# A change to a kernel

A Trainium2 kernel in raw Bass. Each change is traced through the code before it is run; then its result is given, and at the end why.

## The inputs

The reference program's inputs, by name, type and shape:

~~~text
L0_attn_x: float32 [8, 1024, 256]
L0_attn_W_in: float32 [256, 1024]
L0_attn_W_conv: float32 [512, 3]
L0_attn_W_x: float32 [512, 48]
L0_attn_W_dt: float32 [16, 512]
L0_attn_b_dt: float32 [512]
L0_attn_A_log: float32 [512, 16]
L0_attn_D_param: float32 [512]
L0_attn_W_out: float32 [512, 256]
L0_ffn_router_w: float32 [8, 256]
L0_ffn_wg: float32 [8, 256, 1024]
L0_ffn_wu: float32 [8, 256, 1024]
L0_ffn_wd: float32 [8, 1024, 256]
~~~

## The kernel

This version passes the check below. Parts that the changes do not touch are left out, as marked.

~~~python
from contextlib import ExitStack
import concourse.bass as bass
from concourse import mybir
F32 = mybir.dt.float32
F32R = mybir.dt.float32r
BF16 = mybir.dt.bfloat16
F16 = mybir.dt.float16
I32 = mybir.dt.int32
U32 = mybir.dt.uint32
U16 = mybir.dt.uint16
ACT = mybir.ActivationFunctionType
ALU = mybir.AluOpType
AX = mybir.AxisListType
P = 128
BATCH, SEQ, DM = 8, 1024, 256
TOK = BATCH * SEQ
DI, NST, RANK = 512, 16, 16
XD = RANK + 2 * NST
CL = 512
CHUNKS = TOK // CL
DT = DI // P
LT = CL // P
KD = DM // P
TILES = TOK // P
TG, TI = 4, TOK // P // 4
EPS = 1e-5
HIGH_BITS = -1 << 12
EXP_AND_LOG = "natural_log_exp_and_others"
NE, FF = 8, 1024
CAP = max(1, int(1.25 * TOK / NE))
LB = 2
N_TAPS = 3
GATE = [f"r{t}" for t in range(DT)]
FRONT = ["xd", "ud0", "ud1", "cT"] + [f"d{t}" for t in range(DT)]
RAW = [f"u{t}" for t in range(DT)]
# ... lines 36 to 45 stand in the diff
           "lg": (0, 57, 57, 61, 62)}
READ_AT = {"r0": 3, "r1": 5, "C0": 4, "C1": 11, "r2": 9, "r3": 14, "xd": 25, "cT": 27, "u0": 37, "d0": 29, "d1": 34,
           "d2": 37, "d3": 40, "u1": 45, "ud0": 48, "u2": 54, "xt0": 52, "xt1": 54, "ud1": 57, "u3": 63, "lg": 63}
BEFORE_TURN = ('C0', 'cT', 'd0', 'o1', 'r0', 'r3', 'u3', 'ud0', 'ud1')
O_BLOCKS = ((2, 3), (0, 1))
SLOTS = NST * DT
SUM_LATE_AT = 24
SEED_AT, ACC_READ_AT = (7, 9), (7, 9)
SILU_AT, EXP_AT, LN_AT, NORM_AT, GATE_AT = 19, (42, 46), (49, 50), (40, 44, 45, 47), {5: 1, 6: 0}
SMALL_AT, ADD_AT, DU_AT = 9, 15, 15
DBU = [n % 3 for n in range(NST - 1)] + [1]
DBU_BACK = [next(k for k in range(1, NST) if DBU[(n - k) % NST] == DBU[n]) for n in range(NST)]
CARRY_ORDER = [n - DBU_BACK[n] for n in range(3, NST)] + [(n - DBU_BACK[n]) % NST for n in range(3)]
CARRY_HELD = NST - 2
FIRST_DECAY_AT = 59
BG = 2
GROUPS = NST // BG
LEAD_FILLS = 12
LEAD_READS = 0
FIRST = [f"v{t}" for t in range(DT)]
FIRST_FILL_AT = {"v0": (0, 0, 0, 0, 0, 0, 2), "v1": (1, 0, 0, 0, 1, 2, 3), "v2": (0, 2, 2, 3, 3, 4, 5), "v3": (1, 5,
                 6, 6, 8, 8, 9), "r0": (0, 6, 11), "r1": (0, 11, 13), "r2": (1, 12, 14), "r3": (0, 16, 16), "xd":
                 (0, 20, 21, 22, 24), "u0": (1, 21, 22, 24, 27, 27, 28), "cT": (0, 28), "d0": (1, 32), "d1": (0,
                 32), "d2": (1, 33), "u1": (1, 38, 38, 40, 41, 42, 46), "d3": (0, 35), "ud0": (0, 46), "u2": (1, 46,
                 49, 50, 52, 52, 54), "ud1": (0, 51), "u3": (0, 55, 56, 59, 60, 61, 62)}
FIRST_READ_AT = {"r0": 12, "r1": 15, "r2": 16, "r3": 18, "xd": 27, "cT": 30, "u0": 31, "d0": 33, "d1": 35, "d2": 37,
                 "u1": 48, "d3": 39, "ud0": 51, "u2": 62, "ud1": 54, "u3": 63, "v0": 3, "v1": 4, "v2": 6, "v3": 13}
FIRST_SILU_AT, FIRST_EXP_AT, FIRST_LN_AT = 20, (42, 44), (47, 48)
class Stage:
    def __init__(self, c, parity, main, front, raw, close):
        self.c, self.parity, self.other = c, parity, 1 - parity
        self.main, self.front, self.raw, self.close = main, front, raw, close
        self.last = close and not main
        first = isinstance(c, int) and c == 0
        fill_at = {**FILL_AT, **FIRST_FILL_AT} if first else FILL_AT
        self.fill_at = dict(sorted(fill_at.items(), key=lambda x: x[1][1]))
        self.read_at = {**READ_AT, **FIRST_READ_AT} if first else READ_AT
        self.silu_at = FIRST_SILU_AT if first else SILU_AT
        self.exp_at, self.ln_at = (FIRST_EXP_AT, FIRST_LN_AT) if first else (EXP_AT, LN_AT)
        self.soft_order = sorted(self.exp_at + self.ln_at)
        self.fills = [n for n in self.fill_at if n in GATE and main or n in FRONT and front or n in RAW and raw
                      or n in (CLOSE_LAST if self.last else CLOSE) and close or n in FIRST]
    def base(self):
        first = LEAD_FILLS + len(FIRST) + len(GATE) + len(FRONT) + len(RAW)
        if not isinstance(self.c, int) or 1 <= self.c < CHUNKS - 1:
            return self.c * len(FILL_AT) + (first - len(FILL_AT))
        if self.c < 1:
            return LEAD_FILLS
        last = first + len(FILL_AT) * (CHUNKS - 2) - len(RAW)
        return last + (len(GATE) + len(CLOSE) if self.c == CHUNKS else 0)
    def nth_full(self, name):
        return self.base() + sorted(self.fills, key=lambda x: (self.fill_at[x][-1], x not in BEFORE_TURN)).index(name)
    def base_read(self):
        k = len(VECTOR_READ)
        if not isinstance(self.c, int):
            first = LEAD_READS + len(FIRST) + len(GATE) + len(FRONT) + len(RAW)
            return self.c * (len(FILL_AT) - k) + (first - len(FILL_AT) + k)
        return self.base() - (LEAD_FILLS - LEAD_READS) - max(0, self.c - 1) * k
    def nth_read(self, name):
        read = [x for x in self.fills if x not in VECTOR_READ]
        return self.base_read() + sorted(read, key=lambda x: self.read_at[x]).index(name)
    def wait_bank(self, pe, name, ring_read, rows_summed, scanned):
        same = [x for x in self.fills if self.fill_at[x][0] == self.fill_at[name][0]]
        k = same.index(name)
        if k and same[k - 1] in VECTOR_READ:
            pe.wait_ge(rows_summed, self.c * LT - (LB if same[k - 1] == "o0" else 0))
        else:
            wait_over(pe, ring_read, self.nth_read(same[k - 1]) + 1 if k else self.base_read())
        late = [x for x in same if self.fill_at[x][1] > EARLY_SLOT]
        if self.main and self.fill_at[name][0] == EARLY_BANK and late and name == late[0]:
            pe.wait_ge(scanned, self.c * SLOTS + EARLY_SLOT + 1)
    def early_bank_free(self):
        used = [x for x in self.fills if self.fill_at[x][0] == EARLY_BANK and x in self.read_at
                and self.read_at[x] <= EARLY_AT]
        return self.nth_read(max(used, key=lambda x: self.read_at[x])) + 1 if used else self.base_read()
    def da_bank_free(self, slot):
        return self.c * SLOTS + slot - (3 if slot == EARLY_SLOT + 2 else 1)
    def state_before(self, n, back):
        if n >= back:
            return (self.c * NST + (n - back), n - back, self.parity) if self.main else None
        before_ran = self.close
        return (self.c * NST + (n - back), n - back + NST, self.other) if before_ran else None
def over_chunks(eng, emit):
    emit(Stage(0, 0, True, True, True, False))
    for c in range(1, CHUNKS - 3):
        emit(Stage(c, c % 2, True, True, True, True))
    emit(Stage(CHUNKS - 3, 1, True, True, True, True))
    emit(Stage(CHUNKS - 2, 0, True, True, False, True))
    emit(Stage(CHUNKS - 1, 1, True, False, False, True))
    emit(Stage(CHUNKS, 0, False, False, False, True))
def wait_over(eng, semaphore, value):
    if not isinstance(value, int) or value > 0:
        eng.wait_ge(semaphore, value)
def attention(nc, a, dram, k, logits, ident):
    with ExitStack() as ctx:
        def sb(name, shape, dt=F32):
            return ctx.enter_context(nc.sbuf_tensor(name, shape, dt))
        def sem(name):
            return ctx.enter_context(nc.semaphore(name))
        w_u = sb("w_u", [P, N_TAPS, KD, DI])
# ... lines 146 to 220 left out
        ring_full = sem("ring_full")
        ring_read = sem("ring_read")
# ... lines 223 to 230 left out
        da_ready = sem("da_ready")
# ... lines 232 to 270 left out
        LEAD = ["e0", "e1", "e2", "e3", "xd", "ud0", "d0", "d1", "d2", "d3", "cT", "ud1"]
        acc_flat = [acc[:].rearrange("p t q -> p (t q)") for acc in acc_bank]
        lead_bank = {"e0": acc_flat[0], "e1": acc_flat[1], "e2": hd_bank, "e3": w2_bank, "xd": gen_bank[0],
                     "ud0": gen_bank[1], "d0": da_bank[0], "d1": da_bank[1], "d2": acc_flat[0], "d3": acc_flat[1],
                     "cT": hd_bank, "ud1": w2_bank}
# ... lines 276 to 282 left out
        def _(sp):
# ... lines 284 to 305 left out
            def chunk(s):
# ... lines 307 to 315 left out
                if s.main and s.front:
                    r3_full, next_column = value(s.nth_full("r3") + 1), value(c * HALF_PADDED + (HALF_PADDED + 1 + parity))
                if s.front:
                    xd_read = value(s.nth_read("xd") + 1)
# ... lines 320 to 446 left out
        def _(act):
# ... lines 448 to 460 left out
            act.wait_ge(a_step, 1)
            nc.scalar.activation(a_neg[:], a_exp[:], ACT.Copy, scale=-1.0).then_inc(a_step, 1)
            act.wait_ge(ring_full, LEAD.index("ud0") + 1)
            nc.scalar.activation(yacc[0][:, 0, :], lead_bank["ud0"][:], ACT.Copy).then_inc(lead_evicted, 1)
            for h in range(2):
                half = slice(h * (DT // 2), (h + 1) * (DT // 2))
                for t in range(h * (DT // 2), (h + 1) * (DT // 2)):
                    act.wait_ge(lead_relu, t + 1)
                    nc.scalar.activation(tmp[:, t, :], lead_bank[f"d{t}"][:], ACT.Abs, bias=b_dt[:, t:t + 1]
                                         ).then_inc(lead_abs, 1)
                act.wait_ge(lead_abs, (h + 1) * (DT // 2))
                nc.scalar.activation(tmp[:, half, :], tmp[:, half, :], ACT.Exp, scale=-1.0).then_inc(soft_step, 1)
                act.wait_ge(soft_step, 2 * h + 1)
                nc.scalar.activation(tmp[:, half, :], tmp[:, half, :], ACT.Ln, bias=1.0).then_inc(soft_step, 1)
            act.wait_ge(ring_full, LEAD.index("ud1") + 1)
            nc.scalar.activation(yacc[0][:, 1, :], lead_bank["ud1"][:], ACT.Copy).then_inc(lead_evicted, 1)
            act.wait_ge(a_step, 2)
            def read_fill(s, name):
                c, other = s.c, s.other
                bank = gen_bank[s.fill_at[name][0]]
                act.wait_ge(ring_full, s.nth_full(name) + 1)
                what, j = name.rstrip("0123"), int(name[-1]) if name[-1].isdigit() else 0
                if what in ("u", "v"):
                    if j == 0:
                        act.wait_ge(u_ready, c + 2 if what == "u" else 1)
                    last = nc.scalar.activation(u_raw[:, j, :], bank[:], ACT.Copy)
                elif what == "r":
                    if j == 0:
                        act.wait_ge(delta_ready, c + 1)
                    last = nc.scalar.activation(tmp[:, j, :], bank[:], ACT.Copy)
                elif what == "xd":
                    act.wait_ge(b_stored, c * 16 + 16)
                    last = nc.scalar.activation(xdT[:], bank[0:XD, :], ACT.Copy)
                elif what == "ud":
                    last = nc.scalar.activation(yacc[other][:, j, :], bank[:], ACT.Copy)
                elif what == "cT":
                    if s.close:
                        act.wait_ge(summed, c * (NST * LB))
                        act.wait_ge(scaled, c * (NST * LB))
                    last = nc.scalar.activation(c_tok[other][:], bank[:, 0:LT * XD].rearrange(
                        "p (l n) -> p l n", l=LT), ACT.Copy)
                elif what == "d":
                    if j == 0:
                        act.wait_ge(gate_ready, c + 1)
                    nc.scalar.activation(tmp[:, j, :], bank[:], ACT.Abs, bias=b_dt[:, j:j + 1])
                    last = nc.scalar.activation(delta[other][:, j, :], bank[:], ACT.Relu, bias=b_dt[:, j:j + 1])
                elif what == "C":
                    last = nc.scalar.activation(yT[:, :, j * P:(j + 1) * P], bank[:].rearrange(
                        "p (t q) -> p t q", t=DT), ACT.Copy)
                elif what == "xt":
                    last = nc.scalar.activation(x1T[:, j, :], bank[:], ACT.Copy)
                else:
                    dst = logits[:, bass.ds((c - 1) * (LT * NE), LT * NE)]
                    last = nc.scalar.activation(dst, bank[:, 0:LT * NE], ACT.Copy)
                last.then_inc(ring_read, 1)
            def scale_state(state, i):
                index, n, parity = state
                act.wait_ge(w2_ready, index * LB + (i + 1))
                if not isinstance(index, int) or index >= 2:
                    act.wait_ge(acc_added, index * LB + (i - 3))
                nc.scalar.activation(hTC[(2 * n + i) % 4][:], w2_bank[:], ACT.Copy,
                                     scale=c_tok[parity][:, LB + i, RANK + NST + n:RANK + NST + n + 1]
                                     ).then_inc(scaled, 1)
            def chunk(s):
                c, parity, other = s.c, s.parity, s.other
                for slot in range(SLOTS):
                    n, t = slot // DT, slot % DT
                    if s.main:
                        if slot == 0:
                            act.wait_ge(delta_ready, c + 1)
                        if slot != EARLY_SLOT:
# ... lines 532 to 545 stand in the diff
                        nc.scalar.activation(yT[:, :, (LB + i) * P:(LB + i + 1) * P], acc_bank[i][:], ACT.Copy
                                             ).then_inc(acc_read, 1)
                    for name in s.fills:
                        if s.read_at.get(name) == slot:
                            read_fill(s, name)
                    if s.last and slot == READ_AT["C1"]:
                        act.wait_ge(top_shifted, 1)
                        nc.scalar.activation(tops["exps"], tops["shifted"], ACT.Exp).then_inc(top_exp, 1)
                    if slot == EARLY_AT and s.main:
                        en, et = EARLY_SLOT // DT, EARLY_SLOT % DT
                        wait_over(act, ring_read, s.early_bank_free())
                        nc.scalar.activation(gen_bank[EARLY_BANK][:], delta[parity][:, et, :], ACT.Exp,
                                             scale=a_neg[:, et, en:en + 1]).then_inc(da_ready, 1)
                    if slot == s.silu_at and s.main:
                        act.wait_ge(ring_read, s.nth_read("r3") + 1)
                        if s.front:
                            act.wait_ge(du_ready, c + 1)
                            act.wait_ge(seeded, c * LB + LB)
                            nc.scalar.activation(u[:], u_raw[:], ACT.Silu).then_inc(u_ready, 1)
                        wait_over(act, gated, c * 2)
                        nc.scalar.activation(gate[:], tmp[:], ACT.Silu).then_inc(gate_ready, 1)
                        nc.scalar.preload_act_table_set(EXP_AND_LOG)
                    if slot in s.exp_at and s.front:
                        h = s.exp_at.index(slot)
                        if h == 0:
                            act.wait_ge(ring_read, s.nth_read("d3") + 1)
                        half = slice(h * (DT // 2), (h + 1) * (DT // 2))
                        nc.scalar.activation(tmp[:, half, :], tmp[:, half, :], ACT.Exp, scale=-1.0
                                             ).then_inc(soft_step, 1)
                    if slot in s.ln_at and s.front:
                        h = s.ln_at.index(slot)
                        act.wait_ge(soft_step, c * 4 + (5 + s.soft_order.index(s.exp_at[h])))
                        half = slice(h * (DT // 2), (h + 1) * (DT // 2))
                        nc.scalar.activation(tmp[:, half, :], tmp[:, half, :], ACT.Ln, bias=1.0
                                             ).then_inc(soft_step, 1)
                    if slot == FIRST_DECAY_AT and s.front and parity == 0:
                        act.wait_ge(first_scaled, c // 2 + 1)
                        nc.scalar.activation(first_da[:], first_arg[:], ACT.Exp).then_inc(first_decay, 1)
                    if slot in NORM_AT and s.close and not s.last:
                        l = NORM_AT.index(slot)
                        if l == 0:
                            act.wait_ge(shift_ready, c)
                            wait_over(act, x1_stored, c * 32 - 32)
                        nc.scalar.activation(x1[:, l, :], resid[:, l, :], ACT.Identity, bias=shift[:, l:l + 1],
                                             scale=rstd[:, l:l + 1]).then_inc(x1_ready, 1)
            def close_last(h):
                first = O_BLOCKS[h][0]
                act.wait_ge(shift_ready, CHUNKS - 1 + h + 1)
                if h == 0:
                    act.wait_ge(x1_stored, (CHUNKS - 1) * 32)
                for l in O_BLOCKS[h]:
                    nc.scalar.activation(x1[:, l, :], resid[:, l, :], ACT.Identity, bias=shift[:, l:l + 1],
                                         scale=rstd[:, l:l + 1]).then_inc(x1_ready, 1)
                act.wait_ge(closing_turned, h + 1)
                nc.scalar.activation(x1T[:, :, first * P:(first + LB) * P], da_bank[h][:].rearrange(
                    "p (k q) -> p k q", k=KD), ACT.Copy).then_inc(closing_copied, 1)
            over_chunks(act, chunk)
            for h in range(len(O_BLOCKS)):
                close_last(h)
            act.wait_ge(closing_routed, 1)
            nc.scalar.activation(logits[:, (CHUNKS - 1) * LT * NE:CHUNKS * LT * NE], w2_bank[:, 0:LT * NE], ACT.Copy
                                 ).then_inc(ring_read, 1)
        @block.vector
        def _(dve):
            dve.wait_ge(consts_set, N_CONSTS)
            nc.vector.tensor_scalar(group_rest[:], distance[:].rearrange("p e i -> p (e i)"), -TI, None,
                                    ALU.bitwise_and).then_inc(table_step, 1)
            nc.vector.tensor_scalar(behind[:], order[:], float(P), None, ALU.is_gt).then_inc(table_step, 1)
            dve.wait_ge(table_step, 1)
            nc.vector.tensor_scalar(k["same_rows"][:], group_rest[:], 0.0, None, ALU.is_equal).then_inc(table_step, 1)
            nc.vector.tensor_scalar(k["same_expert"][:], group_rest[:], 0.0, None, ALU.is_equal).then_inc(table_step, 1)
            dve.wait_ge(table_step, 3)
            nc.vector.tensor_tensor(k["earlier"][:], k["same_rows"][:], behind[:], ALU.mult).then_inc(table_step, 1)
# ... lines 619 to 639 left out
            dve.wait_ge(ring_full, LEAD.index("xd") + 1)
            nc.vector.tensor_copy(xdT[:], lead_bank["xd"][0:XD, :]).then_inc(lead_copied, 1)
# ... lines 642 to 645 left out
            dve.wait_ge(ring_full, LEAD.index("cT") + 1)
            nc.vector.tensor_copy(c_tok[0][:], lead_bank["cT"][:, 0:LT * XD].rearrange("p (l n) -> p l n", l=LT)
# ... lines 648 to 665 left out
            def add_state(s, state, l):
                index, n, parity = state
                dve.wait_ge(hd_ready, index * LB + (l + 1))
                if n == 0 and index == 0:
                    dve.wait_ge(lead_evicted, DT + 2)
                    dve.wait_ge(lead_copied, 2)
                elif n == 0:
                    dve.wait_ge(ring_read, s.base_read())
                else:
                    dve.wait_ge(summed, index * LB + (l - 1))
                nc.vector.scalar_tensor_tensor(
                    out=yacc[parity][:, l, :], in0=hd_bank[:],
                    scalar=c_tok[parity][:, l, RANK + NST + n:RANK + NST + n + 1],
                    in1=yacc[parity][:, l, :], op0=ALU.mult, op1=ALU.add).then_inc(summed, 1)
            def sum_rows(s, name):
                c = s.c
                dve.wait_ge(rows_loaded, c * 16)
                dve.wait_ge(ring_full, s.nth_full(name) + 1)
                wait_over(dve, x1_ready, c * LT - LT)
                for l in O_BLOCKS[int(name[1])]:
                    nc.vector.tensor_tensor(resid[:, l, :], gen_bank[s.fill_at[name][0]][:, l % 2 * DM:(l % 2 + 1) * DM],
                                            x_rows[:, l, :], ALU.add).then_inc(rows_summed, 1)
            def measure_rows(s, name):
                dve.wait_ge(rows_summed, s.c * LT - (LB if name == "o0" else 0))
                for l in O_BLOCKS[int(name[1])]:
                    nc.vector.bn_stats(stats[:, l, :], resid[:, l, :]).then_inc(rows_measured, 1)
            def aggregate_rows(s, name):
                for l in O_BLOCKS[int(name[1])]:
                    nc.vector.bn_aggr(mean_var[:, l, :], stats[:, l, :]).then_inc(moments_ready, 1)
            chain = [0]
            def link(*several):
                for ins in several:
                    chain[0] += 1
                    ins.then_inc(top_step, 1)
                dve.wait_ge(top_step, chain[0])
            def close_last(s):
                v, c = nc.vector, s.c
                scores = logits[:, 0:EARLY * NE].rearrange("p (t e) -> p t e", e=NE)
                dve.wait_ge(ring_read, Stage(CHUNKS - 1, 1, True, False, False, True).nth_read("lg") + 1)
                link(v.tensor_reduce(tops["row_max"], scores, AX.X, ALU.max))
                v.tensor_tensor(tops["shifted"], scores, tops["row_max"].to_broadcast([P, EARLY, NE]), ALU.subtract
                                ).then_inc(top_shifted, 1)
                dve.wait_ge(gate_ready, c)
                dve.wait_ge(acc_read, c * LB)
                late = slice(LB * P, LT * P)
                v.tensor_tensor(yT[:, :, late], yT[:, :, late], gate[:, :, late], ALU.mult).then_inc(gated, 1)
                dve.wait_ge(ring_read, s.nth_read("C1") + 1)
                early = slice(0, LB * P)
                v.tensor_tensor(yT[:, :, early], yT[:, :, early], gate[:, :, early], ALU.mult).then_inc(gated, 1)
                first_choice(v, link, tops, EARLY, k["first_wins"][:], scores)
                sum_rows(s, "o0")
                measure_rows(s, "o0")
                dve.wait_ge(rows_measured, c * LT - LB)
                dve.wait_ge(shift_ready, c - 1)
                aggregate_rows(s, "o0")
                dve.wait_ge(top_exp, 1)
                left_over(v, link, tops)
                sum_rows(s, "o1")
                measure_rows(s, "o1")
                dve.wait_ge(rows_measured, c * LT)
                aggregate_rows(s, "o1")
                second_choice(v, link, tops, EARLY, k["first_wins"][:])
                link(v.tensor_tensor(k["fw"][:, :, :, 0:TI - 1].rearrange("p g e i -> p i g e"),
                                     by_group(tops["equal"]), by_group(tops["key"]), ALU.add))
            def chunk(s):
                c, parity = s.c, s.parity
                for slot in range(SLOTS):
                    n, t = slot // DT, slot % DT
                    if s.main:
                        dve.wait_ge(da_ready, c * 64 + DA_ORDER.index(slot) + 1)
                        if t == 0:
                            if parity == 0:
                                dve.wait_ge(dbu_ready, c * NST + n + 1)
                            else:
                                dve.wait_ge(folded, (c - 1) // 2 * NST + n + 1)
                            done = n - DBU_BACK[n]
                            if done >= 0 or s.close:
                                dve.wait_ge(w2_ready, c * (NST * LB) + LB * done + LB)
                            if done >= 0 and parity == 0:
                                dve.wait_ge(carried, c * (NST // 2) + CARRY_ORDER.index(done) + 1)
                            if done < 0 and parity == 1:
                                dve.wait_ge(carried, c * (NST // 2) + (CARRY_ORDER.index(done + NST) + 1 - NST // 2))
# ... lines 748 to 755 stand in the diff
                        if s.close and not s.last:
                            sum_rows(s, "o0")
                            measure_rows(s, "o0")
                        if s.main:
                            add_state(s, s.state_before(n, 1), 1)
                        if s.close and not s.last:
                            dve.wait_ge(rows_measured, c * LT - LB)
                            wait_over(dve, shift_ready, c - 1)
                            aggregate_rows(s, "o0")
                    if slot == SUM_LATE_AT and s.close and not s.last:
                        sum_rows(s, "o1")
                        measure_rows(s, "o1")
                    if slot == SUM_LATE_AT + 1 and s.close and not s.last:
                        dve.wait_ge(rows_measured, c * LT)
                        aggregate_rows(s, "o1")
            over_chunks(dve, chunk)
            close_last(Stage(CHUNKS, 0, False, False, False, True))
        @block.tensor
        def _(pe):
            pe.wait_ge(xt_loaded, 16)
            pe.wait_ge(w_loaded, 16)
            for t in range(DT):
                for k in range(KD):
                    last = nc.tensor.matmul(lead_bank[f"e{t}"][:], w_staging[:, k, t * P:(t + 1) * P],
                                            xT[:, k, N_TAPS - 1:N_TAPS - 1 + CL], start=k == 0, stop=k == KD - 1)
                last.then_inc(ring_full, 1)
            pe.wait_ge(weights_in, N_WEIGHTS * 16)
            for t in range(DT):
                if t < DT - 1:
                    pe.wait_ge(lead_u, t + 1)
                else:
                    pe.wait_ge(u_ready, 1)
                last = nc.tensor.matmul(lead_bank["xd"][0:XD, :], w_x[:, t, :], u[:, t, :], start=t == 0, stop=t == DT - 1)
            last.then_inc(ring_full, 1)
            pe.wait_ge(diag_ready, DT)
            def lead_ud(j):
                for t in range(DT):
                    last = nc.tensor.matmul(lead_bank[f"ud{j}"][:, t * P:(t + 1) * P], u[:, t, j * P:(j + 1) * P],
                                            diag_d[:, t, :], start=True, stop=True)
                last.then_inc(ring_full, 1)
            lead_ud(0)
            pe.wait_ge(lead_copied, 1)
            for t in range(DT):
                nc.tensor.matmul(lead_bank[f"d{t}"][:], w_dt[:, t * P:(t + 1) * P], xdT[0:RANK, :], start=True, stop=True
                                 ).then_inc(ring_full, 1)
            for l in range(LT):
                last = nc.tensor.matmul(lead_bank["cT"][:, l * XD:(l + 1) * XD], xdT[:, l * P:(l + 1) * P],
                                        ident[0:XD, 0:XD], start=True, stop=True)
            last.then_inc(ring_full, 1)
            lead_ud(1)
            pe.wait_ge(late_in, N_LATE * 16)
            pe.wait_ge(taps_ready, N_TAPS)
            def fill(s, name, part):
                c, other = s.c, s.other
                bank = gen_bank[s.fill_at[name][0]]
                parts = len(s.fill_at[name]) - 1
                if part == 0:
                    s.wait_bank(pe, name, ring_read, rows_summed, scanned)
                what, j = name.rstrip("0123"), int(name[-1]) if name[-1].isdigit() else 0
                if what in ("u", "v"):
                    if j == 0 and part == 0:
                        pe.wait_ge(xt_loaded, c * 16 + 48 if what == "u" else 32)
                    if name == "v1" and part == 0:
                        pe.wait_ge(lead_evicted, DT + 1)
                    tap, k = part // KD, part % KD
                    last = nc.tensor.matmul(bank[:], w_u[:, tap, k, j * P:(j + 1) * P], xT[:, k, tap:tap + CL],
                                            start=part == 0, stop=part == parts - 1)
                elif what == "r":
                    if j == 0 and part == 0:
                        pe.wait_ge(xr_loaded, c * 16 + 16)
                    last = nc.tensor.matmul(bank[:], w_r[:, part, j * P:(j + 1) * P], xT_r[:, part, :], start=part == 0,
                                            stop=part == KD - 1)
                elif what == "xd":
# ... lines 829 to 832 left out
                elif what == "cT":
                    pe.wait_ge(ring_read, s.nth_read("xd") + 1)
                    for l in range(LT):
                        last = nc.tensor.matmul(bank[:, l * XD:(l + 1) * XD], xdT[:, l * P:(l + 1) * P],
                                                ident[0:XD, 0:XD], start=True, stop=True)
                elif what == "d":
                    last = nc.tensor.matmul(bank[:], w_dt[:, j * P:(j + 1) * P], xdT[0:RANK, :], start=True, stop=True)
                elif what == "ud":
                    for t in range(DT):
                        last = nc.tensor.matmul(bank[:, t * P:(t + 1) * P], u[:, t, j * P:(j + 1) * P],
                                                diag_d[:, t, :], start=True, stop=True)
                elif what == "C":
                    pe.wait_ge(summed, c * (NST * LB) + (j - 1))
                    for t in range(DT):
                        last = nc.tensor.transpose(bank[:, t * P:(t + 1) * P], yacc[other][:, j, t * P:(t + 1) * P],
                                                   ident[:])
                elif what == "o":
                    if part == 0:
                        pe.wait_ge(gated, c * 2 + (j - 1))
                    for l, t in [(l, t) for l in O_BLOCKS[j] for t in range(DT)][2 * part:2 * part + 2]:
                        last = nc.tensor.matmul(bank[:, l % 2 * DM:(l % 2 + 1) * DM], yT[:, t, l * P:(l + 1) * P],
                                                w_out[:, t, :], start=t == 0, stop=t == DT - 1)
                elif what == "xt":
                    if j == 0:
                        pe.wait_ge(x1_ready, c * LT)
                    for l in range(LT):
                        last = nc.tensor.transpose(bank[:, l * P:(l + 1) * P], x1[:, l, j * P:(j + 1) * P], ident[:])
                else:
                    if part == 0:
                        pe.wait_ge(ring_read, s.nth_read("xt1") + 1)
                    for k in range(KD):
                        last = nc.tensor.matmul(bank[:, part * NE:(part + 1) * NE], x1T[:, k, part * P:(part + 1) * P],
                                                w_rt[:, k, :], start=k == 0, stop=k == KD - 1)
                if part == parts - 1:
                    last.then_inc(ring_full, 1)
            def turn(state, l):
                index, n, _ = state
                if l < LB:
                    wait_over(pe, summed, index * LB + l)
                    bank, done = hd_bank, hd_ready
                else:
                    wait_over(pe, scaled, index * LB + (l - LB))
                    bank, done = w2_bank, w2_ready
                for t in range(DT):
                    last = nc.tensor.transpose(bank[:, t * P:(t + 1) * P], hst[DBU[n]][:, t, l * P:(l + 1) * P],
                                               ident[:])
                last.then_inc(done, 1)
            def accumulate(state, i):
                index, n, _ = state
                pe.wait_ge(scaled, index * LB + (i + 1))
                for t in range(DT):
                    last = nc.tensor.matmul(acc_bank[i][:, t, :], hTC[(2 * n + i) % 4][:, t * P:(t + 1) * P], ident[:],
                                            start=False, stop=n == NST - 1, is_transpose=True, skip_group_check=True)
                last.then_inc(acc_added, 1)
            def seed(s, i):
                c = s.c
                pe.wait_ge(u_ready, c + 1)
                if s.close:
                    pe.wait_ge(acc_read, c * LB + (i - 1))
                for t in range(DT):
                    last = nc.tensor.matmul(acc_bank[i][:, t, :], diag_d[:, t, :], u[:, t, (LB + i) * P:(LB + i + 1) * P],
                                            start=t == 0, stop=False, skip_group_check=True)
                last.then_inc(seeded, 1)
            def chunk(s):
                c = s.c
                for slot in range(SLOTS):
                    n, q = slot // DT, slot % DT
                    one, two = s.state_before(n, 1), s.state_before(n, 2)
                    for name in s.fills:
                        if name in BEFORE_TURN:
                            for part in [k for k, at in enumerate(s.fill_at[name][1:]) if at == slot]:
                                fill(s, name, part)
                    if slot == DT and c == 0:
                        pe.wait_ge(lead_evicted, DT + 2)
                        pe.wait_ge(lead_copied, 2)
# ... lines 908 to 914 stand in the diff
                        seed(s, SEED_AT.index(slot))
                    for name in s.fills:
                        if name not in BEFORE_TURN:
                            for part in [k for k, at in enumerate(s.fill_at[name][1:]) if at == slot]:
                                fill(s, name, part)
            def close_last(h):
                first = O_BLOCKS[h][0]
                pe.wait_ge(x1_ready, (CHUNKS - 1) * LT + (h + 1) * LB)
                for kk in range(KD):
                    for i in range(LB):
                        last = nc.tensor.transpose(da_bank[h][:, (kk * LB + i) * P:(kk * LB + i + 1) * P],
                                                   x1[:, first + i, kk * P:(kk + 1) * P], ident[:])
                last.then_inc(closing_turned, 1)
                pe.wait_ge(closing_copied, h + 1)
                for l in O_BLOCKS[h]:
                    for kk in range(KD):
                        last = nc.tensor.matmul(w2_bank[:, l * NE:(l + 1) * NE], x1T[:, kk, l * P:(l + 1) * P],
                                                w_rt[:, kk, :], start=kk == 0, stop=kk == KD - 1)
                if h == len(O_BLOCKS) - 1:
                    last.then_inc(closing_routed, 1)
            over_chunks(pe, chunk)
            for h in range(len(O_BLOCKS)):
                close_last(h)
def make_ident(nc, ident):
    with nc.semaphore("ident_step") as ident_step, nc.Block() as block:
        @block.gpsimd
        def _(pool):
            nc.gpsimd.memset(ident[:], 0.0).then_inc(ident_step, 1)
            pool.wait_ge(ident_step, 1)
            nc.gpsimd.affine_select(out=ident[:], in_=ident[:], compare_op=ALU.not_equal, fill=1.0, base=0,
                                    pattern=[[-1, P]], channel_multiplier=1).then_inc(ident_step, 1)
            pool.wait_ge(ident_step, 2)
ST = CAP // P
SJ = 2
JT = ST // SJ
CHUNK = ((0, 4), (4, 3), (7, 3))
UNITS = (2, 4, 5)
JC = len(CHUNK)
FT_ = FF // P
NS = JC * FT_
WIDE = 4 * P
LAG, HS = 3, 6
PIECE = 2 * KD * P
PIECES = FT_ + FT_ // 2
NV = 5
QT = TILES // 8
PREPARE_AT = {1: (0, 1), 2: (2, 3), 3: (4, 5), 5: (6, 7), 6: (8, 9), 7: (10, 11), 9: (12, 13)}
LIST_AT = {6: (0, 1), 7: (2, 3), 8: (4, 5), 10: (6, 7)}
READ_LIST_AT = 11
TURN_AT = {16: 0, 17: 1, 18: 2}
LATE_TURN_AT = {1: 3, 2: 4}
FIRST_TURN_AT = {1: 2, 2: 3, 3: 4}
EVICT_AT = {LAG + FT_ * (j + 1): j for j in range(JC - 1)}
EVICT_LAST_AT = LAG - 1
G = 4
NG = TILES // G
ROW_BUFFERS = 14
IN_LIST, FREE_ROWS = 5, 2
ON_ACT = [3] * NG
FIRST_NORM_AT, NORM_LAG = 5, 4
MEASURE_OWN_AT = {15: 0, 22: 1}
OWN_NORM_AT = 21
LAST = NE - 1
def weight_buffers(nc, ctx):
    def sb(name, shape, dt=F32):
        return ctx.enter_context(nc.sbuf_tensor(name, shape, dt))
    def sem(name):
        return ctx.enter_context(nc.semaphore(name))
    raw = sb("w_raw", [P, PIECES * PIECE])
    part = [sb(f"w_part{i}", [P, PIECES * PIECE], F32R) for i in range(2)]
    mask = sb("w_mask", [P, 3 * PIECE], I32)
# ... lines 986 to 1039 left out
def route(nc, a, k, w, logits, ident):
    with ExitStack() as ctx:
# ... lines 1042 to 1047 left out
        tops.update({name: sb(f"last_{name}", [P, LT, 1])[:] for name in TOP_THIN})
        same_expert, same_rows = k["same_expert"], k["same_rows"]
        minus_half_same, earlier = k["minus_half_same"], k["earlier"]
# ... lines 1051 to 1070 left out
        slot = sb("slot", [P, 4 * P], U16)
        bank = ctx.enter_context(nc.psum_tensor("flip", [P, 4 * P], F32))
        total = ctx.enter_context(nc.psum_tensor("total", [P, 3], F32))
        before = [ctx.enter_context(nc.psum_tensor(f"before{i}", [P, 1], F32)) for i in range(2)]
# ... lines 1075 to 1178 left out
        def _(dve):
# ... lines 1180 to 1263 left out
            link(v.tensor_scalar(slot[:], bank[:], float(P - 1), None, ALU.add))
            def flat(t):
                return t[:].rearrange("p g e i -> p (g e i)")
            mark(v.tensor_scalar(flat(k["low"]), slot[:], P - 1, None, ALU.bitwise_and))
            link(v.tensor_scalar(flat(k["high"]), slot[:], 7, None, ALU.logical_shift_right))
def experts(nc, a, k, w, dram, ident, out):
    with ExitStack() as ctx:
# ... lines 1271 to 1792 left out
        def _(pe):
# ... lines 1794 to 1807 left out
            def turn(e, u):
                pe.wait_ge(gathered[u], (e + 1) * (SJ * 16))
                if u == 0:
                    pe.wait_ge(token_ready, e + 1)
                if u >= 2:
                    pe.wait_ge(tr_read, e * JT + u - 1)
                for kk in range(KD):
                    for s in range(SJ):
                        last = nc.tensor.transpose(tr_bank[u % 2][:, kk, s * P:(s + 1) * P],
                                                   xg[:, u * SJ + s, kk * P:(kk + 1) * P], ident[:])
                last.then_inc(tr_full, 1)
# ... lines 1819 to 1851 left out
            def expert(e, par, kind):
                if kind == "start":
                    make_list(0, range(8), True)
                    for u in range(UNITS[0]):
                        turn(0, u)
                    return
                late = FIRST_TURN_AT if kind == "mid0" else LATE_TURN_AT
                for n in range(NS):
# ... lines 1860 to 1862 left out
                    if n in late:
                        turn(e, late[n])
# ... lines 1865 to 1870 left out
                    if n in TURN_AT:
                        turn(e + 1, TURN_AT[n])
# ... lines 1873 to 1876 left out
def build(nc, a, out):
    with ExitStack() as ctx:
# ... lines 1879 to 1890 left out
        k.update({
# ... lines 1892 to 1925 left out
~~~

## The check

Each version is built for the chip and then run in the instruction-level simulator with its race detector on. The run must end, and the outputs must be finite and agree with the reference within bounds. A version can fail by a data race, a semaphore race, a deadlock, NaN or inf, wrong values, a read of memory that it has not written, or a refusal by the build. The simulator fills memory that was never written with NaN and refuses most reads of bytes that still belong to an earlier tile.

## Change 1, to the kernel above

~~~diff
--- before.py
+++ after.py
@@ -36,10 +36,15 @@
 CLOSE = ["C0", "C1", "o0", "o1", "xt0", "xt1", "lg"]
 CLOSE_LAST = CLOSE[:4]
 VECTOR_READ = ("o0", "o1")
-EARLY_SLOT, EARLY_AT, EARLY_BANK, EARLY_STATE = 20, 16, 1, 4
+EARLY_SLOT, EARLY_AT, EARLY_BANK, EARLY_STATE = 20, 15, 1, 4
+SUM_AT = {4 * n + 2 * l + 1: (n, l) for n in range(16) for l in range(2) if n != EARLY_STATE + 1}
+SUM_AT.update({17: SUM_AT.pop(15), 18: SUM_AT[17]})
+TURN_ORDER = {n: ((0,), (2,), (1,), (3,)) for n in range(16)}
+TURN_ORDER[EARLY_STATE] = ((2,), (), (0,), (3, 1))
+TURN_ORDER[EARLY_STATE + 1] = ((0,), (1,), (2,), (3,))
 DA_ORDER = sorted(range(64), key=lambda slot: EARLY_AT + 0.5 if slot == EARLY_SLOT else slot)
 FILL_AT = {"r0": (0, 0, 1), "r1": (1, 1, 4), "C0": (0, 3), "r2": (0, 6, 7), "C1": (1, 8), "r3": (1, 11, 11),
-           "o0": (0, 14, 16, 17, 18), "o1": (1, 21, 21, 22, 23), "xd": (0, 21, 23, 23, 23), "cT": (0, 26),
+           "o0": (0, 15, 16, 17, 18), "o1": (1, 21, 21, 22, 23), "xd": (0, 21, 23, 23, 23), "cT": (0, 26),
            "u0": (1, 27, 29, 30, 31, 33, 34), "d0": (0, 28), "d1": (0, 30), "d2": (0, 35),
            "u1": (1, 37, 39, 40, 40, 41, 43), "d3": (0, 37), "u2": (1, 45, 45, 46, 50, 50, 50), "ud0": (0, 46),
            "xt0": (0, 49), "xt1": (0, 52), "u3": (1, 54, 56, 57, 59, 60, 61), "ud1": (0, 55),
@@ -532,14 +537,14 @@
                             wait_over(act, scanned, s.da_bank_free(slot))
                             nc.scalar.activation(da_bank[t % 2][:], delta[parity][:, t, :], ACT.Exp,
                                                  scale=a_neg[:, t, n:n + 1]).then_inc(da_ready, 1)
-                    if t == 3 and s.state_before(n, 1) is not None:
+                    if t == (0 if n == EARLY_STATE else 1) and s.state_before(n, 2) is not None:
+                        scale_state(s.state_before(n, 2), 1)
+                    if t == (2 if n == EARLY_STATE else 3) and s.state_before(n, 1) is not None:
                         if n == 1 and c == 0:
                             act.wait_ge(lead_copied, 2)
                         elif n == 1:
                             act.wait_ge(ring_read, s.base_read())
                         scale_state(s.state_before(n, 1), 0)
-                    if t == 1 and s.state_before(n, 2) is not None:
-                        scale_state(s.state_before(n, 2), 1)
                     if slot in ACC_READ_AT and s.close:
                         i = ACC_READ_AT.index(slot)
                         act.wait_ge(acc_added, c * (NST * LB) + (i - 1))
@@ -748,8 +753,8 @@
                         decay = gen_bank[EARLY_BANK] if slot == EARLY_SLOT else da_bank[t % 2]
                         nc.vector.tensor_tensor_scan(hst[DBU[n]][:, t, :], decay[:], dbu[DBU[n]][:, t, :],
                                                      0.0, ALU.mult, ALU.add).then_inc(scanned, 1)
-                    if t % 2 == 1 and n != EARLY_STATE + 1 and s.state_before(n, 1) is not None:
-                        add_state(s, s.state_before(n, 1), t // 2)
+                    if slot in SUM_AT and s.state_before(SUM_AT[slot][0], 1) is not None:
+                        add_state(s, s.state_before(SUM_AT[slot][0], 1), SUM_AT[slot][1])
                     if slot == EARLY_SLOT:
                         if s.main:
                             add_state(s, s.state_before(n, 1), 0)
@@ -908,7 +913,8 @@
                     if q == 0 and one is not None:
                         pe.wait_ge(scanned, one[0] * DT + DT)
                     if one is not None:
-                        turn(one, ((0, 1, 2, 3) if n == EARLY_STATE + 1 else (0, 2, 1, 3))[q])
+                        for l in TURN_ORDER[n][q]:
+                            turn(one, l)
                     if q % 2 == 1 and two is not None:
                         accumulate(two, q // 2)
                     if slot in SEED_AT and s.main:
~~~

### Trace

1. Hunks in diff order.
 - Hunk 1a: `EARLY_AT` 16 → 15. This moves the ScalarE write of `gen_bank[1]` (the decay of slot 20) and its place in `DA_ORDER`.
 - Hunk 1b: new `SUM_AT`, which places VectorE's `add_state` (reads `hd_bank`, adds into `yacc`, increments `summed`).
 - Hunk 1c: new `TURN_ORDER`, which orders PE transposes into `hd_bank` (l 0, 1) and `w2_bank` (l 2, 3).
 - Hunk 1d: `o0` parts move from 14,16,17,18 to 15,16,17,18 on bank 0.
 - Hunk 2: in ScalarE's chunk, `scale_state` for i=1 (two back) now comes first, at t=0 when n=4, else t=1. The i=0 call comes at t=2 when n=4, else t=3.
 - Hunk 3: VectorE's `add_state` goes by `SUM_AT`.
 - Hunk 4: PE loops over `TURN_ORDER[n][q]`.

2. `SUM_AT` by hand. The comprehension gives slot 4n+2l+1 → (n,l) for n≠5: slots 1,3,5,7,...,17,19,25,27,...
 - Slot 15 is (3,1) and slot 17 is (4,0).
 - In `SUM_AT.update({17: SUM_AT.pop(15), 18: SUM_AT[17]})` the dict display is evaluated left to right before the update. Pop gives (3,1), and `SUM_AT[17]` is still (4,0).
 - Result: 13→(3,0), 17→(3,1), 18→(4,0), 19→(4,1), then slot 20 adds (5,0).
 - `add_state(s, s.state_before(n, 1), 0)` at slot 20 has n=5, so its state is 4. The `l=1` add for n=5 follows under a later slot.
 - The order of adds stays (n,0),(n,1), and none is lost or doubled.

3. `TURN_ORDER`: n=4 gives q0: l=2; q1: none; q2: l=0; q3: l=3 then l=1. n=5 gives 0,1,2,3. Others give 0,2,1,3.
 - Each l occurs once. The `hd_bank` order is 0,1 and the `w2_bank` order is 2,3, as the counts of `hd_ready` and `w2_ready` require.

4. Names: state k is the one before n=k+1, with c=1, index = 16+k. `turn` l=0 waits `summed >= 2*index`; l=1 waits 2*index+1; l=2 waits `scaled >= 2*index`; l=3 waits 2*index+1.
 - `add_state` l waits `hd_ready >= 2*index+l+1` and, for k > 0, `summed >= 2*index+l-1`.
 - `scale_state` i waits `w2_ready >= 2*index+i+1` and `acc_added >= 2*index+i-3`.
 - All are tied to index, so movement cannot break bank reuse. Deadlock and the slot-bound waits are still to be checked.

5. Order of ScalarE `scale_state`. n=3: t=1 (slot 13) gives state before(3,2) = state 1, i=1; t=3 (slot 15) gives state 2, i=0. n=4: slot 16 gives state 2, i=1; slot 18 gives state 3, i=0. n=5: slot 21 gives state 3, i=1; slot 23 gives state 4, i=0.
 - The sequence is (1,1),(2,0),(2,1),(3,0),(3,1),(4,0): consistent.
 - Within one slot only one of the two conditions is true, so their swap in the text has no effect.
 - The n=1 special wait sits in the i=0 branch at t=3, unchanged.

6. Can the new ScalarE call at slot 16 deadlock? It needs `w2_ready` for state 2, l=3, which PE turns at n=3, q=3 (slot 15). That turn waits `scaled >= 2*index+1`, meaning state 2 i=0, at ScalarE slot 15. Then slot 16 follows: fine.
 - Its `acc_added >= 2*index-2` is state 1's i=0 accumulate. PE does `accumulate(two, q // 2)` with `two`=state 1 at n=3, q=1 (slot 13): earlier.
 - Slot 18's state 3 i=0 needs PE's l=2 turn at slot 16, which waits `scaled >= 2*index` (state 2, i=1, ScalarE slot 16). It needs `acc_added >= 2*index-3`, state 1 i=1, at PE slot 15. Closed.
 - PE slot 19: l=3 waits state 3 i=0, ScalarE slot 18; l=1 waits `summed` for (4,0), VectorE slot 18, which needs PE l=0 at slot 18. Closed.

7. PE slot 18's l=0 of state 3 waits `summed >= 2*index`, i.e. state 2's l=1, i.e. (3,1), VectorE slot 17. That add needs `hd_ready` from PE slot 14 (n=3, q=2, l=1), which waits for VectorE slot 13. Closed.
 - VectorE slot 17 is reached after scans 15, 16, 17, which wait on ScalarE's `da_ready`.
 - PE accumulates at n=4: q=1 (slot 17) takes state 2 i=0 (ScalarE slot 15); q=3 (slot 19) takes state 2 i=1 (ScalarE slot 16). Closed.

8. Early decay. `DA_ORDER` key is 15.5 for slot 20: 0..15, 20, 16, 17, 18, 19, 21. In ScalarE's loop the normal decay of slot 15 precedes the `EARLY_AT` block of slot 15, then slot 16. Consistent.
 - The `da_bank` write for slot n waits `scanned`: `da_bank_free(slot)` = c*64+slot-1, with slot 22 using slot-3 = 19. Bank 0 was last read at slot 18, so 19 scans suffice.
 - Slots 21 and 20: slot 21 uses bank 1, last used at slot 19, and waits 20. Fine.

9. Bank 1 freedom at slot 15. `early_bank_free` picks bank 1 reads with `read_at <= 15`: r1 (5), C1 (11), r3 (14). The latest is r3 at 14, also earlier than the early block on ScalarE itself.
 - First chunk c=0: bank 1 fills are v1, v3, r2 plus later ones. Reads are v1 4, v3 13, r2 16. The new limit excludes r2, at 16.
 - Does r2 use bank 1 in chunk 0? `"r2": (1, 12, 14)` with `FIRST_READ_AT` r2 = 16: yes. PE fills r2 in bank 1 at slots 12..14, and ScalarE reads it at slot 16, after the block at slot 15.
 - With `EARLY_AT` = 16, in the old loop `read_fill` preceded the early block inside slot 16, and `early_bank_free` returned nth_read(r2)+1. Now `used` = {v1, v3}, and the result is nth_read("v3")+1.

10. Consequence in chunk 0. By slot 15 ScalarE has read v3 (slot 13), so `ring_read` reaches that target without r2.
 - nth_read sorts by read_at: v0 3, v1 4, v2 6, r0 12, v3 13, r1 15, r2 16, r3 18. v3 has index 4; the wait is base+5, already passed.
 - ScalarE then writes Exp into `gen_bank[1]` whole. PE's r2 fill waits v3's read too, via `wait_bank`: `same` order by first slot is v1 (0), v3 (5), r2 (12), so r2 waits nth_read(v3)+1.
 - Thus PE's r2 matmuls and ScalarE's Exp both wait on the same read, and no printed wait orders them against each other.

11. Could another wait order them? At slot 15 ScalarE reads r1 before the early block, and `read_fill` waits `ring_full >= nth_full("r1")+1`. Fill ends: r1 13, r2 14, so r1's wait does not imply r2 complete.
 - At slot 15 t=3, state i=0 for n=3 precedes it too: `scale_state(state 2, 0)` waits `w2_ready` for l=2, turned by PE at slot 13 (n=3, q=1). PE's BEFORE_TURN excludes r2, so r2 fills at slots 12 and 14 after turns. Slot 13's turn says nothing of slot 14's part.
 - The decay of slot 15 waits `scanned >= 14`, VectorE's. VectorE slot 13's add of (3,0) needs only PE's slot 12 turn.
 - Hence r2's second matmul, PE slot 14, is unordered with ScalarE's Exp.

12. The other side: even if PE wins, ScalarE's Exp overwrites r2 before its read at slot 16. `tmp[:, 2, :]` would then carry decay, and gate would be wrong. The race is met first, for the write to a PSUM bank by PE and by ScalarE has no order. The Trainium skill states that a PE write and a ScalarE write on one bank and quadrant at once is a `PSUM_COLLISION`.
 - VectorE's slot-20 scan would read what results.

13. Does PE wait `scanned` later for r2? In `wait_bank`, `late` holds fills with first slot > 20, so r2 at 12 gets no such wait. Deadlock is not met: `ring_read` and `ring_full` counts are untouched.

14. Remaining: `o0` starting at 15 on bank 0 with C0, r2 (default) prior, r2 read at 9. Its `gated` wait and BEFORE_TURN membership are unchanged, and nth_full sorts by last part 18, unchanged. VectorE's `sum_rows` slot for o0 is in left-out or diff lines around slot 20; the position is unaltered.

15. Forecast. The steady chunks close; chunk 0 does not. The Exp into `gen_bank[1]` at slot 15 comes before `read_fill` of r2 (slot 16) and unordered with r2's matmul at PE slot 14. The detector should meet this access pair first, before any comparison; wrong values in the gate would follow behind it.

Verdict before the run: it fails with a data race (chance of passing: 4 in 100).

### Result

The version failed with a data race.

~~~text
PsumBankConflict: PSUM bank conflict (core 0): Activation WRITE(gen1) and the earlier PE WRITE(gen1) both use PSUM bank 7, partitions 0-31, and nothing orders them: the earlier instruction is PE instruction #122 and engine Activation is only synchronized with PE instructions through #117.
Prior Instruction I-11605 :  PE Matmult out=[dt.float32@gen1_set:[[512, 128], [1, 512]]] in=[dt.float32@xT_r_set+512:[[1024, 128], [1, 512]], dt.float32@w_r_set+768:[[1024, 128], [1, 128]]] start_tensor_calc=False stop_tensor_calc=True tile_size=(128, 128) tile_position=(0, 0)  update:S[ring_full]++1
Current Instruction I-2010 : ACT Activation wait:S[ring_read]>=5 out=[dt.float32@gen1_set:[[512, 128], [1, 512]]] in=[dt.float32@delta0_set:[[2048, 128], [1, 512]], 0, dt.float32@a_neg_set+5:[[64, 128], [1, 1]], 0] func=ActivationFunctionType.Exp  update:S[da_ready]++1
~~~

## Trying a fix

Steps 9 to 11 found it: PE #122, reading `w_r_set+768`, is r2's part 1; the Activation write waits only `ring_read>=5`, v3's read, and knows PE through #117. Chunk 0's r2 must be read before the early block, so `FIRST_READ_AT` must follow `EARLY_AT` to 15.

~~~diff
--- before.py
+++ after.py
@@ -74,5 +74,5 @@
                  32), "d2": (1, 33), "u1": (1, 38, 38, 40, 41, 42, 46), "d3": (0, 35), "ud0": (0, 46), "u2": (1, 46,
                  49, 50, 52, 52, 54), "ud1": (0, 51), "u3": (0, 55, 56, 59, 60, 61, 62)}
-FIRST_READ_AT = {"r0": 12, "r1": 15, "r2": 16, "r3": 18, "xd": 27, "cT": 30, "u0": 31, "d0": 33, "d1": 35, "d2": 37,
+FIRST_READ_AT = {"r0": 12, "r1": 15, "r2": 15, "r3": 18, "xd": 27, "cT": 30, "u0": 31, "d0": 33, "d1": 35, "d2": 37,
                  "u1": 48, "d3": 39, "ud0": 51, "u2": 62, "ud1": 54, "u3": 63, "v0": 3, "v1": 4, "v2": 6, "v3": 13}
 FIRST_SILU_AT, FIRST_EXP_AT, FIRST_LN_AT = 20, (42, 44), (47, 48)
~~~

ScalarE now reads r2 at slot 15, before the early Exp, after `ring_full` proves its fill done; `early_bank_free` rises to 7. The tie with r1 keeps the order r1, r2 in both the loop and the stable sort, so counts hold. The read needs PE slot 14, which needs VectorE slot 13, so no cycle appears. The remaining risk is a hazard in left-out lines that the first fault hid, such as one exposed by the new turn order. Chance of passing: 88 in 100.

The patched version passed the check.

The pass confirms that r2's read at slot 15, ahead of the early block, closes the conflict and that no other fault shows in the check; the patched version was not run on a chip. The patch cures the fault and keeps `EARLY_AT` at 15 and every other hunk. It gives up one slot of slack between r2's last matmul, in PE slot 14, and its read. No hunk was tested alone, so none is proven by itself.

## Why change 1 failed

The rule is in the code: `early_bank_free` counts only readers with `read_at <= EARLY_AT`, so the read of each fill that is put in the bank ahead of the early write must fall within that limit. The message states only the missing order.

In the passing kernel the limit was 16, which included r2. The slot-16 `read_fill` also came before the early block in ScalarE's own order.

A chip would be harmed: the Trainium skill gives a collision for PE and ScalarE writes to one bank and quadrant at once, which nothing in the failing version rules out. Even without overlap r2 is overwritten before its read.

The trace in hindsight. Steps 9 and 11 decided it, and the message and the patched version's pass agree with them.

False steps:
- Step 2, "follows under a later slot": the printed `add_state(s, s.state_before(n, 1), 1)` stands in the same slot-20 block.
- Step 6, "state 1's i=0 accumulate": 2*index-2 is state 0's i=1, PE slot 11.
- Step 6, "state 1 i=1, at PE slot 15": 2*index-3 is state 1's i=0, PE slot 13.
- Step 14, "left-out or diff lines": `sum_rows(s, "o0")` is printed, in that slot-20 block.
- Step 10, "no printed wait orders them": r2's first matmul (slot 12) is ordered before the block, because ScalarE's read of r1 waits for r1's last matmul (slot 13), later in PE's queue. Only the second matmul is unordered, as step 11 says.

None touches the finding. The wrong gate values of step 12 were not seen in any run.

To carry over. When a slot constant that selects readers by `read_at <= EARLY_AT` moves earlier, recompute the selected set for each schedule table, the first chunk's included, and check that the read of each fill put in that bank ahead of the new write still precedes that write. Fills that come later in the bank may be read later.
